# A change to a kernel

A Trainium2 kernel in raw Bass. Each change is traced through the code before it is run; then its result is given, and at the end why.

## The inputs

From the reference program:

~~~python
kernel_name = 'mk_gnn_preln_d1_gnn_r32_a49891'
_drawn_inputs = setup_inputs
def setup_inputs(seed: int=0):
    np.random.seed(seed)
    _w = jnp.asarray
    def _rec_inputs():
        import jax
        import jax.numpy as jnp
        _gk = jax.random.key(seed)
        x = -0.0006008 + 1.001 * jax.random.normal(jax.random.fold_in(_gk, 1), (3125, 256), jnp.float32)
        src = jax.random.randint(jax.random.fold_in(_gk, 2), (50000,), 0, 3125, jnp.int32)
        dst = jnp.minimum((3125 * jax.random.uniform(jax.random.fold_in(_gk, 3), (50000,)) ** 2.0).astype(jnp.int32), 99999)
        _o = jnp.argsort(dst, stable=True)
        src = src[_o]
        dst = dst[_o]
        return (x, src, dst)
    x, src, dst = _rec_inputs()
    def _L0_gnn_setup():
        import jax, jax.numpy as jnp
        import numpy as np
        N_NODES = 10000
        N_EDGES = 10000
        IN_CH = 256
        LATENT = 128
        OUT_CH = 256
        def _glorot(key, fan_in, fan_out):
            s = jnp.sqrt(2.0 / (fan_in + fan_out)).astype(jnp.float32)
            return jax.random.normal(key, (fan_in, fan_out), dtype=jnp.float32) * s
        def _sage_conv(x, src, dst, Wl, Wr, b):
            n = x.shape[0]
            agg = jax.ops.segment_sum(x[src], dst, num_segments=n)
            deg = jax.ops.segment_sum(jnp.ones_like(dst, dtype=x.dtype), dst, num_segments=n)
            mean = agg / jnp.maximum(deg, 1.0)[:, None]
            return mean @ Wl + x @ Wr + b
        key = jax.random.key(seed)
        ks = jax.random.split(key, 16)
        x = jax.random.normal(ks[0], (N_NODES, IN_CH), dtype=jnp.float32)
        edge_index = jax.random.randint(ks[1], (2, N_EDGES), 0, N_NODES, dtype=jnp.int64)
        dims = [(IN_CH, 2 * LATENT), (2 * LATENT, LATENT), (LATENT, 2 * LATENT), (2 * LATENT, OUT_CH)]
        params = {}
        for i, (fi, fo) in enumerate(dims, start=1):
            params[f'Wl{i}'] = _glorot(ks[2 + 3 * (i - 1)], fi, fo)
            params[f'Wr{i}'] = _glorot(ks[3 + 3 * (i - 1)], fi, fo)
            params[f'b{i}'] = jnp.zeros((fo,), dtype=jnp.float32)
        return {'x': x, 'edge_index': edge_index, **params}
    _L0_gnn_all = _L0_gnn_setup()
    _L0_gnn_in = {k: v for k, v in _L0_gnn_all.items() if k in ('Wl1', 'Wr1', 'b1', 'Wl2', 'Wr2', 'b2', 'Wl3', 'Wr3', 'b3', 'Wl4', 'Wr4', 'b4')}
    del _L0_gnn_all
    return {'x': x, 'src': src, 'dst': dst, 'L0_gnn_Wl1': _L0_gnn_in['Wl1'], 'L0_gnn_Wr1': _L0_gnn_in['Wr1'], 'L0_gnn_b1': _L0_gnn_in['b1'], 'L0_gnn_Wl2': _L0_gnn_in['Wl2'], 'L0_gnn_Wr2': _L0_gnn_in['Wr2'], 'L0_gnn_b2': _L0_gnn_in['b2'], 'L0_gnn_Wl3': _L0_gnn_in['Wl3'], 'L0_gnn_Wr3': _L0_gnn_in['Wr3'], 'L0_gnn_b3': _L0_gnn_in['b3'], 'L0_gnn_Wl4': _L0_gnn_in['Wl4'], 'L0_gnn_Wr4': _L0_gnn_in['Wr4'], 'L0_gnn_b4': _L0_gnn_in['b4']}
def setup_inputs(seed=0):
    import zlib
    import numpy as np
    out = dict(_drawn_inputs(seed))
    spreads = {'L0_gnn_b1': (0.0, 0.1),
     'L0_gnn_b2': (0.0, 0.1),
     'L0_gnn_b3': (0.0, 0.1),
     'L0_gnn_b4': (0.0, 0.1)}
    factors = {}
    for name, (base, spread) in spreads.items():
        noise = np.random.default_rng([zlib.crc32(name.encode()), seed]).standard_normal(out[name].shape)
        drawn = base * np.exp(spread * noise) if base else spread * noise
        out[name] = jnp.asarray(drawn.astype(out[name].dtype))
    for name, factor in factors.items():
        out[name] = (out[name] * factor).astype(out[name].dtype)
    return out
~~~

## The kernel

This version passes the check below. Parts that the changes do not touch are left out, as marked.

~~~python
import concourse.bass as bass
from concourse import mybir
from contextlib import ExitStack, contextmanager
class Order:
    def __init__(self, engine, semaphore):
        self.engine, self.semaphore, self.count, self.before = engine, semaphore, 0, 0
    def after(self, instruction):
        instruction.then_inc(self.semaphore, 1)
        self.count += 1
        self.engine.wait_ge(self.semaphore, self.before + self.count)
    @contextmanager
    def rounds(self, done_rounds, per_round, n_rounds):
        start = self.count
        self.before, self.count = done_rounds * per_round + start, 0
        yield
        assert self.count == per_round, (self.count, per_round)
        self.before, self.count = 0, start + per_round * n_rounds
def sage_stack_kernel(nc, x, src, dst, Wl1, Wr1, b1, Wl2, Wr2, b2, Wl3, Wr3, b3, Wl4, Wr4, b4, out):
# ... lines 19 to 162 left out
    def script(q):
        steps = [("step", (w, i)) for w in FILLS[q] for i in range(steps_of([w]))]
        work = []
        for k in range(NT):
            work += [("sum", k)]
            if q == 1 and k in FIRST_LIN_K:
                work += [("lin", 4 * FIRST_LIN_K.index(k) + j) for j in range(4)]
# ... lines 170 to 200 left out
    with ctx:
# ... lines 202 to 360 left out
        lin_ps = pb("lin_ps", [P, 2, 512], f32)
# ... lines 362 to 366 left out
        dve_order = sem("dve_order")
# ... lines 368 to 384 left out
        step_tables = sem("step_tables")
# ... lines 386 to 409 left out
        root_made = sem("root_made")
        shift_made = sem("shift_made")
        h0_made = sem("h0_made")
        h0_high = sem("h0_high")
        h0_low = sem("h0_low")
        h0_turned = sem("h0_turned")
        h0T_copied = sem("h0T_copied")
        hot_made = sem("hot_made")
        hot_used = sem("hot_used")
        window_stored = sem("window_stored")
        batch_made = sem("batch_made")
        batch_used = sem("batch_used")
        heavy_key_made = sem("heavy_key_made")
        heavy_counted = sem("heavy_counted")
        heavy_stored = sem("heavy_stored")
        degree_done = sem("degree_done")
        degree_inverted = sem("degree_inverted")
        degree_turned = sem("degree_turned")
        wr2_loaded = sem("wr2_loaded")
        late_loaded = sem("late_loaded")
        rdeg_made = sem("rdeg_made")
        rdeg_stored = sem("rdeg_stored")
        h0T_stored = [sem(f"h0T_stored_{i}") for i in range(NCH)]
        hT_stored = [None] + [sem(f"hT{i}_stored") for i in range(1, 4)]
        L = range(5)
        self_loaded = [sem(f"self_loaded_{i}") for i in L]
        rdeg_loaded = [sem(f"rdeg_loaded_{i}") for i in L]
        agg_done = [sem(f"agg_done_{i}") for i in L]
        agg_scaled = [sem(f"agg_scaled_{i}") for i in L]
        lin_done = [sem(f"lin_done_{i}") for i in L]
        relu_done = [sem(f"relu_done_{i}") for i in L]
        high_done = [sem(f"high_done_{i}") for i in L]
        low_done = [sem(f"low_done_{i}") for i in L]
        turned = [sem(f"turned_{i}") for i in L]
        turn_copied = [sem(f"turn_copied_{i}") for i in L]
        H_stored = sem("H_stored")
        narrow_done = sem("narrow_done")
        summed = sem("summed")
        H_loaded = [sem(f"H_loaded_{i}") for i in range(NCH - 1)]
        x4_loaded = sem("x4_loaded")
        x4_biased = sem("x4_biased")
        out_made = sem("out_made")
        out_stored = sem("out_stored")
        AGG = [0, 2, 1, 1, 2]
        SELF = [0, 2, 2, 1, 2]
        NEW = [0, 2, 1, 2, 2]
        TURNS = [0, 1, 1, 2, 0]
        LIN = [0, 2, 1, 2, 2]
        NW = 12
        CONSTS_RANK = 8
        CONSTS_FIRST = CONSTS_RANK + 3 + sum(r[4] == 0 for r in RUNS)
        CONSTS_NEXT = CONSTS_FIRST + sum(r[4] == 1 for r in RUNS)
        CONSTS_TURN = CONSTS_NEXT + 1
        CONSTS = CONSTS_TURN + 9
        LATE_KEYS = sum(r[4] > 1 for r in RUNS)
        LATE_CONSTS = len(FOURS) + 1
        LATE = 16 * 5
        x4 = newH[:, :, :, :].rearrange("p t h f -> p (t h f)").bitcast(f32).rearrange("p (t f) -> p t f", t=TPC)
        FULL = (CH, TPC)
        LAST = (TAIL, 1)
        def newH_flat(width):
            return newH[:, :, :, :].rearrange("p t h f -> p (t h f)")[:, 0:TPC * width].rearrange(
                "p (t w) -> p t w", t=TPC)
        def chunk_at(q):
            return ORDER[q] if isinstance(q, int) else q * -1 + NFULL
        def size_of(c):
            return LAST if isinstance(c, int) and c == NFULL else FULL
        def both(q, full, last):
            return full * q - (full - last if not isinstance(q, int) or q > 1 else 0)
        FIRST_BANK = [0, 0, 1, 0, 1]
        def over_places(eng, do, first):
            do(1, 1 - first)
            do(2, first)
            with eng.Fori(1, NCH // 2) as i:
                do(2 * i + 1, 1 - first)
                do(2 * i + 2, first)
        def chunk_cols(c, n):
            return bass.ds(c * CH, n)
        REST_AT = {1: (2, 6, 11), 2: (2, 10), 3: (2, 6, 9)}
        DEGREE_TURN_K, DEGREE_COPY_K = 12, 13
# ... lines 490 to 496 stand in the diff
        H0_LATE_K = (1, 4, 7, 10)
        RANK_K = 2
        CUT_K, CUT_SUM_K, TAKE_K, INVERT_K = 1, 4, 7, (9, 11, 13, 16)
        cuts = [partsT[:, :, :].rearrange("p a b -> p (a b)"),
                newH[:, 0:TPC // 2, :, :].rearrange("p t h f -> p (t h f)")]
        def cuts_of(part):
            first, n, slot, at, wide = part
            return cuts[slot][:, at:at + n * (wide + 1)].rearrange("p (s d) -> p s d", d=wide + 1)
        def wait_h0T(eng, *places):
            for j in places or range(NCH):
                eng.wait_ge(h0T_stored[j], 16)
        def h0_ps(j):
            if j < 3:
                return lin_ps[:, 0, :], lin_ps[:, 1, :]
            return (degree_ps, turn_bank) if j % 2 else (window_ps[:, 0, :], window_ps[:, 1, :])
        def square_ps(i):
            return (turn_bank, lin_ps[:, 0, :], lin_ps[:, 1, :])[i]
        def table_ps(turn, n):
            banks = ((agg_ps[:, 0, :], agg_ps[:, 1, :]), (lin_ps[:, 0, :], lin_ps[:, 1, :]), (degree_ps, turn_bank),
                     (degree_ps, turn_bank), (degree_ps, turn_bank))[turn]
            return [bank[:, 0:n] for bank in banks]
        EDGE_DMAS = 1 + (RFULL > RWIDE) + RP - RFULL
        def load_rows(eng, rows_, edges, loaded, pads):
            eng.dma_start(rows_[0:RWIDE, :], bass.AP(edges.tensor, 0, [[REACH, RWIDE], [1, RLEN]])).then_inc(loaded, 16)
            eng.wait_ge(pads_set, pads)
            if RFULL > RWIDE:
                eng.dma_start(rows_[RWIDE:RFULL, :],
                              bass.AP(edges.tensor, REACH * RWIDE, [[REACH, RFULL - RWIDE], [1, RLEN]])
                              ).then_inc(loaded, 16)
            for at in range(RFULL, RP):
                eng.dma_start(rows_[at:at + 1, 0:E - at * REACH],
                              edges[at * REACH:E].rearrange("(p e) -> p e", p=1)).then_inc(loaded, 16)
        block = ctx.enter_context(nc.Block())
        @block.sync
        def _(sp):
            load_rows(sp, dst_rows, dst, dst_loaded, 1)
            def load_x(c):
                n, t = size_of(c)
                if n == CH:
                    sp.dma_start(x_in[c], x_chunk(c)).then_inc(x_loaded[c], 16)
                else:
                    sp.wait_ge(tail_cleared, 1)
                    for at in (0, TWIN):
                        sp.dma_start(x_in[c][at:at + n, 0, :], x[c * CH:N, :]).then_inc(x_loaded[c], 16)
            def x_chunk(c):
                return x[chunk_cols(c, CH), :].rearrange("(t p) f -> p t f", p=P)
            def store_h0T(j):
                c = ORDER[j]
                n, t = size_of(c)
                sp.wait_ge(h0T_copied, 2 * (j + 1))
                sp.dma_start(hT_d[0][:, :, chunk_cols(c, n)], x_T[c][:, :, 0:n]).then_inc(h0T_stored[j], 16)
            for c in ORDER:
                load_x(c)
            nw = 0
            def small(dst_ap, src_ap, scattered=False):
                nonlocal nw
                nw += 1
                sp.dma_start(dst_ap, src_ap, allow_slow_non_contiguous=scattered).then_inc(weights_loaded, 16)
            for i, w in enumerate((Wl1, Wr1)):
                small(W14[:, i, :, :], w.rearrange("(k p) n -> p k n", p=P))
            for i, w in enumerate((Wl2, Wr2)):
                small((Wl2_sb[:, :, :], Wr2s)[i], w.rearrange("(k p) n -> p k n", p=P))
            for i, w in enumerate((Wl3, Wr3)):
                small(W3s[i], w)
            small(bT[:, 0:2], b1.rearrange("(k p) -> p k", p=P), True)
            small(bT[:, 2:3], b2.rearrange("(k p) -> p k", p=P), True)
            small(bT[:, 3:5], b3.rearrange("(k p) -> p k", p=P), True)
            for i, b in enumerate((b1, b2, b3)):
                small(bias_rows[i][:, 0:b.shape[0]],
                      b.rearrange("(o n) -> o n", o=1).broadcast_to([P, b.shape[0]]))
            assert nw == NW
            for l in (1, 2, 3, 4):
                def load_self(q, l=l):
                    c = chunk_at(q)
                    n, t = size_of(c)
                    if l == 1 and isinstance(q, int) and q <= 2:
                        wait_h0T(sp, *((q,) if q < 2 else ()))
                    sp.dma_start(selfT[:, 0:SELF[l], 0:n], hT_d[l - 1][:, 0:SELF[l], chunk_cols(c, n)]
                                 ).then_inc(self_loaded[l], 16)
                def double_tail(q):
# ... lines 577 to 684 left out
                if l == 1:
                    for q in range(2, NCH - 2):
                        after(q)
                    sp.wait_ge(degree_inverted, BY_STEPS)
# ... lines 689 to 802 left out
        def _(dve):
# ... lines 804 to 897 left out
            def step_keys(turn, piece, win_key, key, tile):
# ... lines 899 to 903 left out
                v.tensor_tensor(step_key[:, a:b, :], twice(key[:, 0:n], n), twice(tile[:, 0:n], n), ALU.add
                                ).then_inc(step_tables, 1)
            def early_tables(piece):
# ... lines 907 to 914 left out
                dve.wait_ge(step_tables, piece + 1)
            def edge_tables():
# ... lines 917 to 919 left out
                v.scalar_tensor_tensor(out=edge_key[:, 0:TUSED], in0=table_ps(2, TUSED)[1], scalar=float(NT),
                                       in1=tile_i[:, 0:TUSED], op0=ALU.mult, op1=ALU.add).then_inc(step_tables, 1)
                dve.wait_ge(step_tables, 3)
            def late_tables(piece):
                a, b = PIECES[piece]
                if piece == 3:
                    dve.wait_ge(step_sources, 1)
                    dve.wait_ge(step_tables, 4)
# ... lines 928 to 1046 left out
            def heavy_of(q):
# ... lines 1048 to 1072 left out
                def note(c, w):
                    dve.wait_ge(rdeg_cleared, ORDER.index(c) + 1 - BY_STEPS)
# ... lines 1075 to 1079 left out
                for c in DUE[q]:
                    if ORDER.index(c) < BY_STEPS:
# ... lines 1082 to 1142 left out
            def degrees(q):
# ... lines 1144 to 1148 left out
                v.reciprocal(rdeg_columns[0:rows_, q, 0:t], rdeg_columns[0:rows_, q, 0:t]).then_inc(degree_inverted, 1)
# ... lines 1150 to 1172 left out
            for q in range(NCH):
                for kind, k in script(q):
# ... lines 1175 to 1188 left out
                    if q >= BY_STEPS and k in INVERT_K:
                        invert_degrees(q, INVERT_K.index(k))
# ... lines 1191 to 1196 left out
                if q == 1:
                    load_heavy(dve, regs, 1)
                    dve.wait_ge(step_tables, 5)
# ... lines 1200 to 1241 left out
        def _(act):
# ... lines 1243 to 1250 left out
            def h0_root(j):
                c = ORDER[j]
                n, t = size_of(c)
                act.wait_ge(moments_made, BEFORE[j + 1])
                a.activation(rstd[:, c, 0:t], moments[c][:, 0:t, 1], ACT.Sqrt, bias=eps[:, 0:1],
                             scale=H0_SCALE ** -2).then_inc(root_made, 1)
            def h0_relu(j, tiles):
                c = ORDER[j]
                n, t = size_of(c)
                act.wait_ge(shift_made, j + 1)
                for i in tiles:
                    if i < t:
                        a.activation(x_in[c][:, i, :], x_in[c][:, i, :], ACT.Relu, bias=shift[:, c, i:i + 1],
                                     scale=rstd[:, c, i:i + 1]).then_inc(h0_made, 1)
            def h0_high_part(j):
                c = ORDER[j]
                n, t = size_of(c)
                act.wait_ge(h0_made, BEFORE[j + 1])
                a.activation(H[:, c * TPC:c * TPC + t, 0, :], x_in[c][:, 0:t, :], ACT.Copy).then_inc(h0_high, 1)
            def h0_copy(j):
                c = ORDER[j]
                n, t = size_of(c)
                act.wait_ge(h0_turned, 2 * j + 2)
                act.wait_ge(h0_low, j + 1)
                for f in range(2):
                    a.activation(x_T[c][:, f, 0:t * P], h0_ps(j)[f][:, 0:t * P], ACT.Copy, scale=1 / H0_SCALE
                                 ).then_inc(h0T_copied, 1)
# ... lines 1278 to 1281 left out
                    ins = a.activation(into[j], square_ps(i)[:, j * width:(j + 1) * width], ACT.Sqrt)
                ins.then_inc(norms_made, 1)
            def root_row(i):
                act.wait_ge(rows_summed, i + 1)
                a.activation(rownorm[:, 2 * i + 1:2 * i + 2], rownorm[:, 2 * i:2 * i + 1], ACT.Sqrt
                             ).then_inc(rows_rooted, 1)
            def step(w, i):
                if i < steps_of([w]) - 1:
                    return
                act.wait_ge(hot_used, HOT_AT[w] + steps_of([w]))
                a.activation(counts[:, :, 2 * w * WIN:2 * (w + 1) * WIN].rearrange("p t (a w) -> p a t w", a=2),
                             window_ps[:, FILL_AT[w] % 2, 0:2 * KEYS].rearrange("p (a w t) -> p a t w", a=2, w=WIN),
                             ACT.Copy).then_inc(window_stored, 1)
            regs = heavy_registers(act, "act")
            done_heavy = act.alloc_register("act_heavy")
            act.reg_mov(done_heavy, 0)
            def heavy_of(q):
                def store(w, first, n):
                    act.wait_ge(heavy_counted, act.snap(done_heavy, min_val=0, max_val=NWIN) + 1)
                    a.activation(counts[:, :, bass.ds(w * WIN, WIN)],
                                 window_ps[:, 0, 0:KEYS].rearrange("p (w t) -> p t w", w=WIN),
                                 ACT.Copy).then_inc(heavy_stored, 1)
                    act.reg_add(done_heavy, done_heavy, 1)
                for c in DUE.get(q, []):
                    heavy_windows(act, c, regs, store)
            def copy_degrees(q):
                n, t = size_of(chunk_at(q))
                act.wait_ge(degree_turned, q + 1)
                if q > 0:
                    act.wait_ge(agg_scaled[1], 2 * q)
                a.activation(rdeg[:, 0:n], degree_ps[:, 0:n], ACT.Copy).then_inc(rdeg_made, 1)
            def relu(l, q):
                n, t = size_of(chunk_at(q))
                bias = {1: 0, 2: 2, 3: 3}[l]
                if not isinstance(q, int) or q > 0:
                    act.wait_ge(hT_stored[l], 16 * q)
                    act.wait_ge(low_done[l], TURNS[l] * q)
                elif l > 1:
                    act.wait_ge(hT_stored[l - 1], 16 * NCH)
                for h in range(NEW[l]):
                    if l == 2:
                        act.wait_ge(summed, q + 1)
                        source = newT[:, 1, 0:n]
                    else:
                        act.wait_ge(lin_done[l], NEW[l] * q + h + 1)
                        source = lin_ps[:, h, 0:n]
                    a.activation(newT[:, h, 0:n], source, ACT.Relu, bias=bT[:, bias + h:bias + h + 1]
                                 ).then_inc(relu_done[l], 1)
            def high_part(l, q, h):
                n, t = size_of(chunk_at(q))
                if l == 1 and q == 0:
                    act.wait_ge(scales_made, 1)
                if l == 1:
                    act.wait_ge(narrow_done, q + 1)
                    if q + 1 >= BY_STEPS and q + 1 < NCH:
                        act.wait_ge(cuts_summed, q + 2 - BY_STEPS)
                else:
                    act.wait_ge(relu_done[l], NEW[l] * q + h + 1)
                if not (isinstance(q, int) and q == 0 and h == 0):
                    act.wait_ge(turned[l], TURNS[l] * q + h)
                a.activation(partsT[:, 0, 0:n], (lin_ps if l == 1 else newT)[:, h, 0:n], ACT.Copy,
                             scale=scale[:, l - 1:l]).then_inc(high_done[l], 1)
            def whole_sources(turn, n, into):
                act.wait_ge(steps_turned, turn + 1)
                if turn == 4:
                    act.wait_ge(step_tables, 4)
                a.activation(into[:, 0:n], table_ps(turn, n)[0], ACT.Copy, bias=float(SRC_MID)
                             ).then_inc(src_whole, 1)
            def spread_sources(piece):
                p0, p1 = PIECES[piece]
                act.wait_ge(within_cut, piece + 2)
                a.activation(step_src[:, p0:p1, :], within_late[:, 0:p1 - p0].unsqueeze(2).broadcast_to(
                    [P, p1 - p0, 2]), ACT.Copy).then_inc(step_sources, 1)
            def first_rows(part, cols, ps):
                act.wait_ge(rank_summed, part)
                a.activation(lo[:, cols], ps, ACT.Relu, bias=below_ones[:, 0:1]).then_inc(lo_made, 1)
            first_rows(1, slice(CUT, BOUNDS), degree_ps[:, 0:BOUNDS - CUT])
            first_rows(2, slice(MID, CUT), turn_bank[:, 0:CUT - MID])
            h0_root(0)
            between = {1: lambda: h0_relu(0, (0, 1)), 2: lambda: h0_relu(0, (2, 3)), 3: lambda: h0_high_part(0),
# ... lines 1362 to 1368 stand in the diff
                    between[i]()
            load_heavy(act, regs, 0)
            heavy_of(-1)
            act.wait_ge(step_tables, 3)
            def h0_whole(j):
                h0_relu(j, range(TPC))
                h0_high_part(j)
            def late_sources(piece):
                p0, p1 = PIECES[piece]
                whole_sources(piece + 1, p1 - p0, whole_late)
# ... lines 1379 to 1390 stand in the diff
                            11: lambda: h0_copy(6), 14: lambda: high_part(1, 0, 0), 23: lambda: copy_degrees(1)}
            for q in range(NCH):
                if q == 2:
                    load_heavy(act, regs, 1)
                    wait_h0T(act)
                for kind, k in script(q):
                    if kind == "step":
                        step(*k)
                    if kind != "sum":
                        continue
                    if q == 0 and k in first_round:
                        first_round[k]()
                    if q == 1 and k in second_round:
                        second_round[k]()
                    if q < 2:
                        continue
                    if k == DEGREE_COPY_K and q < BY_STEPS:
                        copy_degrees(q)
                    if k == RELU_K:
                        relu(1, q - 1)
                    if k == HIGH_K:
                        high_part(1, q - 1, 0)
                heavy_of(q)
            relu(1, NCH - 1)
            high_part(1, NCH - 1, 0)
            for l in (2, 3):
                def place(q, bank):
                    relu(l, q)
                    for h in range(TURNS[l]):
                        high_part(l, q, h)
                place(0, FIRST_BANK[l])
                over_places(act, place, FIRST_BANK[l])
        @block.tensor
        def _(pe):
            m = nc.tensor.matmul
            def sum_below(below, ps, n, at=0):
                for g in range(RG):
                    last = m(ps[:, 0:n], ones16[0:RP, :], below[g][:, at:at + n], start=(g == 0), stop=(g == RG - 1))
                last.then_inc(rank_summed, 1)
            def select_rows(turn, picks, n, at=0):
                for rows_, ps in zip((src16, dst16), table_ps(turn, n)):
                    for g in range(RG):
                        last = m(ps, rows_[0:RP, g * FINE:g * FINE + P], picks[g][:, at:at + n], start=(g == 0),
                                 stop=(g == RG - 1))
                last.then_inc(steps_turned, 1)
            def select_edges():
                for rows_, ps in zip((src16, dst16), table_ps(2, TUSED)):
                    for j in range(REACH // P):
                        last = m(ps[:, j:TUSED:REACH // P], rows_[0:RP, j * P:(j + 1) * P], ident16[0:RP, 0:RP],
                                 start=True, stop=True)
                last.then_inc(steps_turned, 1)
            pe.wait_ge(consts_made, CONSTS_RANK)
            pe.wait_ge(below_made, 1)
            sum_below([below_high[0:RP, g, :] for g in range(RG)], degree_ps, BOUNDS - CUT)
            pe.wait_ge(below_made, 2)
            sum_below([below_mid[0:RP, g, :] for g in range(RG)], turn_bank, CUT - MID)
            pe.wait_ge(rows_shifted, 2)
            pe.wait_ge(steps_chosen, 1)
            select_rows(0, [chosen_first[0:RP, g, :] for g in range(RG)], FIRST)
            pe.wait_ge(steps_chosen, 2)
            select_rows(1, [chosen_next[0:RP, g, :] for g in range(RG)], NEXT - FIRST)
            pe.wait_ge(consts_made, CONSTS_TURN)
            def h0_turn(j):
                c = ORDER[j]
                n, t = size_of(c)
                pe.wait_ge(h0_made, BEFORE[j + 1])
                if j > 0:
                    pe.wait_ge(h0T_copied, 2 * j)
                for f in range(2):
                    for i in range(t):
                        last = nc.tensor.transpose(h0_ps(j)[f][:, i * P:(i + 1) * P],
                                                   x_in[c][:, i, f * P:(f + 1) * P], ident32[:, :])
                    last.then_inc(h0_turned, 1)
            def squares(i):
                sq, width, halves = ((wsq1, D, 2), (wsq2, F2, 2), (wsq3, D, 1))[i]
                pe.wait_ge(squares_made, 2)
                pe.wait_ge(step_tables, 3)
                pe.wait_ge(consts_made, CONSTS + 1)
                if i == 1:
                    pe.wait_ge(degree_inverted, 1)
# ... lines 1471 to 1503 left out
            def heavy_of(q):
# ... lines 1505 to 1519 left out
                def count(c, w):
                    place = ORDER.index(c)
# ... lines 1522 to 1530 left out
                for c in DUE[q]:
                    if ORDER.index(c) < BY_STEPS:
# ... lines 1533 to 1549 left out
                n, t = size_of(chunk_at(q))
                pe.wait_ge(agg_scaled[l], AGG[l] * (q + 1))
                pe.wait_ge(self_loaded[l], 16 * (q + 1))
                if l == 2 and isinstance(q, int) and q == 0:
                    pe.wait_ge(wr2_loaded, 16)
                if l == 3 and isinstance(q, int) and q == 0:
                    pe.wait_ge(late_loaded, LATE)
                if l == 4:
                    if not isinstance(q, int) or q > 0:
                        pe.wait_ge(out_made, both(q, 2, 1))
                    for g in range(2 if n == CH else 1):
                        for i in range(2 if n == CH else 1):
                            rows_ = P if n == CH else n
                            node = (2 * g + i) * P
                            ops = [(aggT[:, k, node:node + rows_], W14[:, 0, k, :]) for k in range(2)]
                            ops += [(selfT[:, k, node:node + rows_], W14[:, 1, k, :]) for k in range(2)]
                            for j, (h, w) in enumerate(ops):
                                last = m(lin_ps[0:rows_, g, i * D:(i + 1) * D], h, w, start=(j == 0),
                                         stop=(j == len(ops) - 1))
                        last.then_inc(lin_done[4], 1)
                    return
                if l > 1 and (not isinstance(q, int) or q > 0):
                    pe.wait_ge(relu_done[l], NEW[l] * q)
                if l == 1:
                    for j in range(8):
                        lin_part(q, j)
                    return
                for h in range(1 if l == 2 else 2):
                    cols = slice(h * P, (h + 1) * P)
                    if l == 2:
                        ops = [(Wr2_sb[:, k, :], selfT[:, k, 0:n]) for k in range(2)]
                    else:
                        ops = [(W3[:, 0, cols], aggT[:, 0, 0:n]), (W3[:, 1, cols], selfT[:, 0, 0:n])]
                    for i, (w, r) in enumerate(ops):
                        last = m(lin_ps[:, h, 0:n], w, r, start=(i == 0), stop=(i == len(ops) - 1))
                    last.then_inc(lin_done[l], 1)
            def narrow_part(q, k):
                n, t = size_of(chunk_at(q))
                if k == 0:
                    pe.wait_ge(relu_done[1], 2 * (q + 1))
                last = m(lin_ps[:, 0, 0:n], Wl2_sb[:, k, :], newT[:, k, 0:n], start=(k == 0), stop=(k == 1))
                if k == 1:
                    last.then_inc(narrow_done, 1)
            def narrow(q):
                for k in range(2):
                    narrow_part(q, k)
            def turn(l, q, h):
                n, t = size_of(chunk_at(q))
                pe.wait_ge(low_done[l], TURNS[l] * q + h + 1)
                if not (isinstance(q, int) and q == 0 and h == 0):
                    pe.wait_ge(turn_copied[l], TURNS[l] * q + h)
                if n == CH:
                    for i in range(t):
                        for part in range(2):
                            last = nc.tensor.transpose(turn_ps[:, 2 * i + part, :],
                                                       partsT[:, part, i * P:(i + 1) * P], ident16[:, :])
                else:
                    last = nc.tensor.transpose(turn_ps[0:STACK, 0, :], partsT[:, 0, 0:STACK], ident16[:, :])
                last.then_inc(turned[l], 1)
            def add_sources(l, q, bank, k, first, final, halves=None):
                c = chunk_at(q)
                n, t = size_of(c)
                if l == 1:
                    k = TILES[k]
                rows_, parts = (STACK, 1) if k == NT - 1 else (P, 2)
                if l == 1 and k == NT - 1:
                    pe.wait_ge(tail_doubled, 16 * (q + 1))
                tile = H_tiles(l, k, 1)[0:rows_, 0, :, :]
                for h in halves or range(AGG[l]):
                    for part in range(parts):
                        last = m((agg_ps, window_ps)[bank][:, h, 0:n], tile[:, part, h * P:(h + 1) * P],
                                 counts[0:rows_, k, chunk_cols(c, n)], start=first and part == 0,
                                 stop=final and part == parts - 1)
                        if l == 1 and first and h == 0 and part == 0:
                            last.then_inc(chunk_begun, 1)
                    if final:
                        last.then_inc(agg_done[l], 1)
            def add_degrees(q):
                c = chunk_at(q)
                n, t = size_of(c)
# ... lines 1630 to 1635 stand in the diff
                    pe.wait_ge(low_done[1], q - 1)
                for i in range(t):
                    for k in range(NT):
                        of = slice(0, TAIL if k == NT - 1 else P)
                        last = m(lin_ps[0:rows_, 0, 2 * i:2 * i + 2], counts[of, k, bass.ds((c * TPC + i) * P, rows_)],
                                 ones16[of, 0:2], start=(k == 0), stop=(k == NT - 1))
                last.then_inc(degree_done, 1)
            def sum_cuts(q):
                pe.wait_ge(cuts_made, q - BY_STEPS + 1)
                if q == BY_STEPS:
                    pe.wait_ge(rdeg_made, BY_STEPS)
                else:
                    pe.wait_ge(degrees_taken, q - BY_STEPS)
                for col, slot, at, n, k, wide in edge_cuts(ORDER[q])[0]:
                    size = wide + 1
                    of = cuts[slot][:, at:at + n * k * size].rearrange("p (n k d) -> p n k d", k=k, d=size)
                    for i in range(k):
                        for j, one in enumerate((ones16[:, :], minus_one[:, 0:1].broadcast_to([P, P]))):
                            last = m(degree_ps[:, col:col + n * wide], one, of[:, :, i, j:j + wide],
                                     start=(i == 0 and j == 0), stop=(i == k - 1 and j == 1))
                last.then_inc(cuts_summed, 1)
            def turn_degrees(q):
                n, t = size_of(chunk_at(q))
                rows_ = P if n == CH else n
                pe.wait_ge(degree_inverted, q + 1)
                if q >= 1:
                    pe.wait_ge(rdeg_made, q)
                for i in range(t):
                    last = m(degree_ps[:, i * P:i * P + rows_], rdeg_columns[0:rows_, q, i:i + 1].broadcast_to([rows_, P]),
                             ident32[0:rows_, 0:rows_], start=True, stop=True)
                last.then_inc(degree_turned, 1)
            for i, w in enumerate(FILLS[-1]):
                if i == 14:
                    pe.wait_ge(lo_made, 2)
                    pe.wait_ge(consts_made, CONSTS)
# ... lines 1671 to 1676 stand in the diff
            for q in range(NCH):
                if q == 2:
                    load_heavy(pe, regs, 1)
                    pe.wait_ge(step_tables, 5)
                pe.wait_ge(window_stored, filled_after(q - 1))
                if q < BY_STEPS:
                    add_degrees(q)
                else:
                    pe.wait_ge(low_done[1], q - 1)
                if q >= 1:
                    pe.wait_ge(agg_scaled[1], 2 * q)
                for kind, k in script(q):
                    if kind == "step":
                        step(*k)
                    if kind == "half":
                        add_sources(1, q, 0, k, k == 0, k == NT - 1, halves=(1,))
                    if kind == "lin":
                        lin_part(q - 1, k)
                    if kind == "narrow":
                        narrow_part(q - 1, k)
                    if kind != "sum":
                        continue
                    if k == 1 and 0 < q < BY_STEPS:
                        pe.wait_ge(degree_inverted, q + 1)
                    if k == CUT_SUM_K and q >= BY_STEPS:
# ... lines 1702 to 1709 stand in the diff
                        pe.wait_ge(below_made, 2 + RG)
                        pe.wait_ge(step_tables, 3)
                        sum_below([picks[0:RP, :] for picks in below_low], degree_ps, MID)
                    if q == 0 and k in SELECT_K:
                        piece = 2 + SELECT_K.index(k)
                        pe.wait_ge(lo_made, 3)
                        pe.wait_ge(norms_made, 1)
                        pe.wait_ge(steps_chosen, piece + 1)
                        pe.wait_ge(step_tables, piece + 1)
                        select_rows(piece + 1, [picks[0:RP, :] for picks in chosen_late[piece - 2]],
                                    PIECES[piece][1] - PIECES[piece][0])
                    if q == 1 and k in H0_LATE_K:
                        if k == H0_LATE_K[0]:
                            pe.wait_ge(rdeg_made, 1)
                            pe.wait_ge(step_tables, 5)
                        h0_turn(3 + H0_LATE_K.index(k))
                    if q == 1 and k == TURN_K:
                        pe.wait_ge(h0T_copied, 2 * NCH)
                    add_sources(1, q, 0, k, k == 0, k == NT - 1, halves=(0,))
                    if k == (FIRST_DEGREE_TURN_K, LAST_DEGREE_TURN_K, DEGREE_TURN_K, NT, NT, NT, NT)[q]:
                        turn_degrees(q)
                    if q >= 1 and k == TURN_K:
                        turn(1, q - 1, 0)
                heavy_of(q)
            def rest(l, q):
                return {1: {1: [lambda: lin(1, q)], 8: [lambda: narrow(q)], 14: [lambda: turn(1, q, 0)]},
                        2: {6: [lambda: lin(2, q)], 18: [lambda: turn(2, q, 0)]},
                        3: {6: [lambda: lin(3, q)], 16: [lambda: turn(3, q, 0)], 22: [lambda: turn(3, q, 1)]},
                        4: {4: [lambda: lin(4, q)]}}[l]
            def first_rests(l):
                return {2: {2: [lambda: lin(2, 0)], 8: [lambda: turn(2, 0, 0)],
                            13: [lambda: lin(2, 1)], 19: [lambda: turn(2, 1, 0)]},
                        3: {2: [lambda: lin(3, 0)], 8: [lambda: turn(3, 0, 0)], 12: [lambda: turn(3, 0, 1)],
                            15: [lambda: lin(3, 1)], 19: [lambda: turn(3, 1, 0)], 22: [lambda: turn(3, 1, 1)]},
                        4: {2: [lambda: lin(4, 0)], 10: [lambda: lin(4, 1)]}}[l]
            for l in (2, 3, 4):
                def place(q, bank):
                    between = rest(l, q - 1)
                    if isinstance(q, int):
                        between = first_rests(l) if q == 2 else {}
                    if not isinstance(q, int) or q > 1:
                        pe.wait_ge(agg_scaled[l], AGG[l] * (q - 1))
                    else:
                        pe.wait_ge(agg_scaled[l - 1], AGG[l - 1] * NCH)
                    for k in range(NT):
                        add_sources(l, q, bank, k, k == 0, k == NT - 1)
                        for do in between.get(k, []):
                            do()
                pe.wait_ge(agg_scaled[l - 1], AGG[l - 1] * (NCH - 1))
                tiles = [(j, k) for j, c in enumerate(ORDER) for k in range(c * TPC, min((c + 1) * TPC, NT))]
                left = [do for _, dos in sorted(rest(l - 1, NCH - 1).items()) for do in dos]
                for i, (j, k) in enumerate(tiles):
                    if i in REST_AT[l - 1]:
                        left.pop(0)()
                    if l == 2 and j < NCH - 1:
                        pe.wait_ge(H_loaded[j], 16)
                    else:
                        pe.wait_ge(turn_copied[l - 1], TURNS[l - 1] * (j + 1))
                    add_sources(l, 0, FIRST_BANK[l], k, i == 0, i == NT - 1)
                over_places(pe, place, FIRST_BANK[l])
            lin(4, NCH - 1)
_INS = ['x', 'src', 'dst'] + [f'L0_gnn_{w}{i}' for i in (1, 2, 3, 4) for w in ('Wl', 'Wr', 'b')]
def kernel(**inputs):
    import numpy as _np
    import concourse.bacc as _bacc
    from concourse import mybir as _mybir
    from concourse.bass_utils import run_bass_kernel_spmd as _run
    nc = _bacc.Bacc("TRN2", target_bir_lowering=False, num_devices=1, dynamic_dma_scratch_size=1024)
    arrays, args = {}, []
    for name in _INS:
        a = _np.ascontiguousarray(inputs[name])
        arrays[f"in_{name}_dram"] = a
        args.append(nc.dram_tensor(f"in_{name}_dram", a.shape, _mybir.dt.from_np(a.dtype), kind="ExternalInput").ap())
    args.append(nc.dram_tensor("out_0_dram", inputs['x'].shape, _mybir.dt.float32, kind="ExternalOutput").ap())
    sage_stack_kernel(nc, *args)
    r = _run(nc, [arrays], core_ids=[0])
    return r.results[0]["out_0_dram"]
~~~

## The check

Each version is built for the chip and then run in the instruction-level simulator with its race detector on. The run must end, and the outputs must be finite and agree with the reference within bounds. A version can fail by a data race, a semaphore race, a deadlock, NaN or inf, wrong values, a read of memory that it has not written, or a refusal by the build. The simulator fills memory that was never written with NaN and refuses most reads of bytes that still belong to an earlier tile.

## Change 1, to the kernel above

~~~diff
--- before.py
+++ after.py
@@ -490,7 +490,8 @@
         RELU_K, HIGH_K = 4, 12
         LOW_K, DEGREE_K, COPY_K = 14, 0, 20
         assert len(FILLS[-1]) == 32
-        H0_TURN_K = (14, 16, 18)
+        H0_FILL = {22: 0, 28: 1}
+        H0_TURN_K = 5
         SQUARES_K = (9, 10, 11)
         FIRST_DEGREE_TURN_K, LAST_DEGREE_TURN_K = 24, 22
         SELECT_K = (13, 19)
@@ -1362,7 +1363,8 @@
                        5: lambda: h0_root(1), 10: lambda: (h0_relu(1, (0,)), h0_high_part(1)),
                        13: lambda: h0_root(2), 16: lambda: whole_sources(2, TUSED, whole[1]),
                        18: lambda: h0_relu(2, (0, 1)), 19: lambda: h0_relu(2, (2, 3)),
-                       20: lambda: h0_high_part(2), 31: lambda: h0_root(3)}
+                       20: lambda: h0_high_part(2), 24: lambda: h0_copy(0), 30: lambda: h0_copy(1),
+                       31: lambda: h0_root(3)}
             for i, w in enumerate(FILLS[-1]):
                 step(w, steps_of([w]) - 1)
                 if i in between:
@@ -1379,12 +1381,13 @@
             first_round = {0: lambda: h0_whole(3), 2: lambda: (h0_root(4), first_rows(3, slice(0, MID),
                                                                                       degree_ps[:, 0:MID])),
                            4: lambda: h0_relu(4, (0, 1)), 5: lambda: h0_relu(4, (2, 3)), 6: lambda: h0_high_part(4),
+                           7: lambda: h0_copy(2),
                            9: lambda: h0_root(5), 10: lambda: (norms(0), norms(1)),
                            11: lambda: (norms(2), h0_relu(5, (0, 1))), 12: lambda: h0_relu(5, (2, 3)),
                            13: lambda: (h0_high_part(5), h0_root(6)), 14: lambda: late_sources(2),
-                           15: lambda: (h0_copy(0), h0_relu(6, (0, 1))), 16: lambda: h0_relu(6, (2, 3)),
-                           17: lambda: (h0_high_part(6), h0_copy(1)), 18: lambda: spread_sources(2),
-                           19: lambda: h0_copy(2), 20: lambda: late_sources(3), 23: lambda: spread_sources(3),
+                           15: lambda: h0_relu(6, (0, 1)), 16: lambda: h0_relu(6, (2, 3)),
+                           17: lambda: h0_high_part(6), 18: lambda: spread_sources(2),
+                           20: lambda: late_sources(3), 23: lambda: spread_sources(3),
                            24: lambda: copy_degrees(0)}
             second_round = {1: lambda: h0_copy(3), 3: lambda: root_row(0), 4: lambda: h0_copy(4),
                             5: lambda: root_row(1), 6: lambda: relu(1, 0), 8: lambda: h0_copy(5),
@@ -1630,6 +1633,7 @@
                 rows_ = P if n == CH else n
                 if q == 0:
                     pe.wait_ge(step_tables, 2)
+                    pe.wait_ge(h0T_copied, 4)
                 elif q == 1:
                     pe.wait_ge(h0T_copied, 6)
                 else:
@@ -1671,6 +1675,9 @@
                     select_edges()
                 if i == len(FILLS[-1]) - 2:
                     load_heavy(pe, regs, 0)
+                if i in H0_FILL:
+                    pe.wait_ge(step_tables, 2)
+                    h0_turn(H0_FILL[i])
                 for j in range(steps_of([w])):
                     step(w, j)
             heavy_of(-1)
@@ -1702,8 +1709,9 @@
                         sum_cuts(q)
                     if q == 0 and k in LOW_AT:
                         pe.wait_ge(h0_low, LOW_AT[k])
-                    if q == 0 and k in H0_TURN_K:
-                        h0_turn(H0_TURN_K.index(k))
+                    if q == 0 and k == H0_TURN_K:
+                        pe.wait_ge(degree_inverted, 1)
+                        h0_turn(2)
                     if q == 0 and k in SQUARES_K:
                         squares(SQUARES_K.index(k))
                     if q == 0 and k == RANK_K:
~~~

### Trace

1. Hunks in order.
 - Constants: `H0_TURN_K` becomes 5; `H0_FILL = {22: 0, 28: 1}` is new.
 - ACT `between`: adds `h0_copy(0)` at fill 24 and `h0_copy(1)` at fill 30 (read `lin_ps` banks 0 and 1, write `x_T`, raise `h0T_copied`).
 - ACT `first_round`: `h0_copy(2)` moves from 19 to 7; `h0_copy(0)` and `h0_copy(1)` leave 15 and 17.
 - `add_degrees(0)`: new wait `h0T_copied >= 4`.
 - PE fill loop: before the steps of fills 22 and 28, wait `step_tables >= 2`, then `h0_turn(0)` or `h0_turn(1)`.
 - PE round 0: `h0_turn(2)` at k=5 behind `degree_inverted >= 1`; the turns at 14, 16, 18 go.

2. Inputs of the moved turns. `h0_turn(0)` waits `h0_made >= BEFORE[1]`; ACT raises those in fills 1 and 2. `h0_turn(1)` needs chunk place 1, whose first tile is finished by `h0_relu(1, (0,))` at fill 10. `h0_turn(2)` needs `h0_relu(2, ...)` at 18 and 19. All three come before the turn's place. Does the identity exist? PE passes `consts_made, CONSTS_TURN` before the fills and `consts_made, CONSTS` at i=14. Which constant is `ident32` is left out, but the `CONSTS_TURN` wait stands directly before `h0_turn`. The old path also passed `CONSTS + 1` in `squares` first, which the new path does not; the printed lines do not show that `ident32` is that last constant.

3. Previous contents of `lin_ps`. `table_ps(1, n)` is `lin_ps` banks 0 and 1, written by `select_rows(1, ...)` before the fills. Who reads it? On ACT, `whole_sources` is called with turn 2 at fill 16 and with turns 3 and 4 through `late_sources`; turn 1 is not called there, so its readers are in DVE's `early_tables`. `step_keys` raises `step_tables`, and `early_tables` ends with `dve.wait_ge(step_tables, piece + 1)`. PE's new wait for 2 is thus the done-count of piece 1. The body is partly left out, but the increment closes its table, and the same count was what `add_degrees(0)` used before overwriting bank 0.

4. Copy counts in the fills. ACT's `h0_copy(0)` at 24 waits `h0_turned >= 2`: `h0_turn(0)` raises it twice, at PE fill 22. It follows ACT's `step` for fill 24, which needs PE's steps of 24, and PE reaches them without needing the copy. PE fill 28 then waits `h0T_copied >= 2`, met by ACT at 24. ACT fill 30 waits `h0_turned >= 4`, met by PE at 28. `add_degrees(0)` waits for 4, met at ACT fill 30. There is no cycle between PE and ACT.

5. The third party is DVE: could `h0_low` come too late? `h0_copy(0)` needs `h0_low >= 1` at ACT 24, `h0_copy(1)` needs 2 at ACT 30 and `h0_copy(2)` needs 3 at round-0 k=7. DVE's places for them are left out. The high parts they follow are made at fills 3, 10 and 20. Round 0 consumes tiles of the first chunks, guarded by `LOW_AT`, so low parts 1 and 2 being made in or near the fills fits. A cycle would need DVE to place one behind later hot tables; nothing printed shows that. This remains a modest risk.

6. `add_degrees(0)` writes `lin_ps` bank 0, which `h0_turn(1)` filled last. Its new wait `h0T_copied >= 4` is both ACT copies of that pair of banks, so the overwrite is closed.

7. `h0_turn(2)` at k=5 overwrites the degree columns in bank 0. DVE's `degrees(0)` reads them and ends with a reciprocal that raises `degree_inverted`; PE waits for 1. Does DVE reach it before k=5? `DEGREE_K` is 0 and PE has issued `add_degrees(0)` before the sums, so the wait is satisfiable unless the left-out dispatch differs. `h0_turn(2)` also waits `h0T_copied >= 4`, already true.

8. Next overwrite of the same banks: `squares(1)` and `squares(2)` at k=10 and 11 use `lin_ps[:, 0, :]` and `lin_ps[:, 1, :]`. Formerly all turns came after them; now `h0_copy(2)` must have read first. The printed waits in `squares` are `squares_made`, `step_tables`, `consts_made` and, for i=1, `degree_inverted`: none names `h0T_copied >= 6`. Is this a race?

9. An indirect order is available. ACT runs `h0_copy(2)` at its sum 7, and ACT is strict FIFO by the Trainium skill's TensorE page. Later window stores on ACT raise `window_stored`. `window_ps[:, FILL_AT[w] % 2, ...]` has two banks, so a PE step reusing a bank needs the store two fills earlier. Round 0 interleaves `("step", (w, i))` items on both engines. A PE step before k=10 that reuses a bank stored after ACT's sum 7 orders the pair. The exact interleaving and the wait inside PE's `step` are left out.

10. The old code shows the same spacing. `norms(1)` and `norms(2)` read `lin_ps` at ACT 10 and 11, and the old `h0_turn(0)` overwrote it at PE 14 with only `norms_made >= 1` printed between. That spacing of three sums, from 11 to 14, resembles 7 to 10 here. It does not prove the new pair; it shows that the step traffic can carry such an order. The suspicion stays open but without a shown failing schedule.

11. Removed side effect: formerly `h0T_copied >= 6` came after the norms on ACT, so `add_degrees(1)` was ordered after them. Now 6 arrives at sum 7, before `norms(1)` and `norms(2)`. Still, at q=1 PE first waits `window_stored, filled_after(0)`, whose last stores on ACT stand after sum 11 if round 0's fills run to the round's end. The later `h0_copy(3)` in round 1 is unaffected: `h0_turn(3)` waits 6 and uses `degree_ps` and `turn_bank`.

12. Other readers of `h0T_copied`: `store_h0T(j)` waits `2 * (j + 1)`, and PE waits `2 * NCH` at q=1, k=`TURN_K`; copies still run in order 0, 1, 2 and then 3 onward, so each count means the same chunk. `x_T` is overwritten earlier, yet `h0_copy` still waits its own turn's reads and `h0_low`. Operands are unchanged: fp32 transposes of 128 by 128 into one 2 KiB bank each, and a ScalarE read of PSUM.

13. Weighing. Counts and waits around the moved turns agree, and overwrites are guarded by `step_tables`, `h0T_copied >= 4` and `degree_inverted`. The riskiest new access is `squares(1)` over bank 0 after `h0_copy(2)`, with only step traffic through `window_stored` to order it; next is the place of `h0_low` on DVE. The forecast is a pass, with a data race as the first alternative.

Verdict before the run: it passes the check (chance of passing: 68 in 100).

### Result

The version passed the check. It also gave the right result on a Trainium2 chip.

## Why change 1 passed

A near version failed with a data race:

~~~text
PsumBankConflict: PSUM bank conflict (core 0): PE WRITE(lin_ps) and the earlier DVE READ(lin_ps) both use PSUM bank 5, partitions 0-31, and nothing orders them: the earlier instruction is DVE instruction #141 and engine PE is only synchronized with DVE instructions through #140.
Prior Instruction I-793 : DVE TensorScalarPtr wait:S[degree_done]>=1 out=[dt.float32@newH_set+828:[[1024, 128], [1, 4]]] in=[dt.float32@lin_ps_set:[[1024, 128], [2, 4]], 1] op0=AluOpType.max reverse0=False op1=AluOpType.bypass reverse1=False apply_transpose=False is_tensor_scalar_addr=False is_scalar_tensor_tensor=False is_tensor_tensor_scan=False negate_second_output=False  update:S[dve_order]++1
[cut]
~~~

From that version to this one:

~~~diff
--- before.py
+++ after.py
@@ -1711,4 +1711,5 @@
                         pe.wait_ge(h0_low, LOW_AT[k])
                     if q == 0 and k == H0_TURN_K:
+                        pe.wait_ge(degree_inverted, 1)
                         h0_turn(2)
                     if q == 0 and k in SQUARES_K:
~~~

The easiest place to break is `h0_turn(2)`, moved in round 0 from k=18, the last of the old places 14, 16, 18, to `H0_TURN_K = 5`. `h0_ps(2)` returns `lin_ps[:, 0, :]` and `lin_ps[:, 1, :]`. `add_degrees(0)` has just put the degree columns in bank 0 of `lin_ps`, and DVE must read them before PE overwrites the bank.

At the old places PE had already run `squares(1)` at k=10, whose `if i == 1: pe.wait_ge(degree_inverted, 1)` ordered that read. At k=5 this wait is still ahead, and the k=1 wait excludes q=0. The added `pe.wait_ge(degree_inverted, 1)` replaces it. The signal comes from the `v.reciprocal(...)` of `degrees(q)`, which follows the read of the columns; the lines between are left out.

The near version differs by that line alone. Its message pairs a PE write to `lin_ps` with DVE #141, I-793, a max that waits for `degree_done` and reads `lin_ps`; PE was synchronized only through #140. The PE write is likely the transpose of `h0_turn(2)`; the message does not print it.

The rule is in the message and on the Trainium skill's PSUM page: two engines using one bank and quadrant must be ordered.

The trace in hindsight. The forecast was right. Step 7 decided it: it closes the DVE read with `degree_inverted`, though step 13 ranks `squares(1)` as riskier.

False: step 10, "with only `norms_made >= 1` printed between". The select at k=13 also prints waits for `lo_made` 3, `steps_chosen` 3 and `step_tables` 3.

Steps 5, 8 and 9 rested on left-out lines: DVE's places for `h0_low`, the rest of `squares` and the step waits. Step 7 left the dispatch of `degrees(0)` open. The simulator pass settles that no deadlock arises and that its race detector finds `squares(1)` ordered after `h0_copy(2)`; the step traffic named in step 9 as the cause remains likely, not shown. The chip run gave the right result separately.

To carry over. When a PSUM write on PE is moved earlier in a round, list the waits it used to stand behind, those inside other helpers such as `squares(1)` included, and check that each reader of the bank is still waited for at the new place.
